# A change to a kernel

A Trainium2 kernel in Tile for eight cores. Each change is traced through the code before it is run; then its result is given, and at the end why.

## The reference

~~~python
import numpy as np
import jax
import jax.numpy as jnp
def _softmax(x, axis=-1):
    return jax.nn.softmax(x, axis=axis)
def _gelu(x):
    return jax.nn.gelu(x, approximate=True)
def _silu(x):
    return jax.nn.silu(x)
def _sigmoid(x):
    return jax.nn.sigmoid(x)
def _layernorm(x, axis=-1, eps=1e-05):
    m = jnp.mean(x, axis=axis, keepdims=True)
    v = jnp.var(x, axis=axis, keepdims=True)
    return (x - m) / jnp.sqrt(v + eps)
def _scatter_add(tgt, idx, src, axis=0):
    return tgt.at[idx].add(src)
def _segment_sum(src, seg, n):
    return jax.ops.segment_sum(src, seg, n)
kernel_name = 'mk_cond_resid_d1_seqx_r2_324d77'
def setup_float32(seed: int=0):
    np.random.seed(seed)
    _w = jnp.asarray
    def _rec_inputs():
        import jax
        import jax.numpy as jnp
        _rk = jax.random.key(0)
        x = 7.22e-05 + 1 * jax.random.normal(jax.random.fold_in(_rk, 1), (16, 512, 1024), jnp.float32)
        _lenS = 512 - jax.random.randint(jax.random.fold_in(_rk, 7), (16,), 0, max(1, 512 // 4) + 1, jnp.int32)
        _lenS2 = 512 - jax.random.randint(jax.random.fold_in(_rk, 8), (16,), 0, max(1, 512 // 4) + 1, jnp.int32)
        cond_2048 = jax.random.bernoulli(jax.random.fold_in(_rk, 11), 0.5063, (16, 1024)).astype(jnp.float32)
        return (x, cond_2048)
    x, cond_2048 = _rec_inputs()
    def _L0_cond_setup():
        import jax, jax.numpy as jnp
        import numpy as np
        NH = 8
        NEG = -1e+30
        key = jax.random.key(0)
        k1, k2, k3, k4 = jax.random.split(key, 4)
        B, D, T = (4, 512, 1024)
        x = jax.random.normal(k1, (B, D, T), dtype=jnp.float32)
        mask = jax.random.randint(k2, (B, T), 0, 2).astype(jnp.float32)
        lim = float(np.sqrt(6.0 / (D + D)))
        Wq = jax.random.uniform(k3, (D, D), dtype=jnp.float32, minval=-lim, maxval=lim)
        Wo = jax.random.uniform(k4, (D, D), dtype=jnp.float32, minval=-lim, maxval=lim)
        return {'x': x, 'mask': mask, 'Wq': Wq, 'Wo': Wo}
    _L0_cond_all = _L0_cond_setup()
    _L0_cond_in = {k: v for k, v in _L0_cond_all.items() if k in ('Wq', 'Wo')}
    del _L0_cond_all
    return {'x': x, 'cond_2048': cond_2048, 'L0_cond_Wq': _L0_cond_in['Wq'], 'L0_cond_Wo': _L0_cond_in['Wo']}
def reference_float32(x, cond_2048, L0_cond_Wq, L0_cond_Wo):
    import jax
    import jax.numpy as jnp
    def _L0_cond_ref(x, mask, Wq, Wo):
        import jax, jax.numpy as jnp
        import numpy as np
        NH = 8
        NEG = -1e+30
        B, D, T = x.shape
        dk = D // NH
        scale = 1.0 / jnp.sqrt(jnp.asarray(dk, x.dtype))
        xt = jnp.transpose(x, (0, 2, 1))
        q = xt @ Wq.T
        qh = q.reshape(B, T, NH, dk).transpose(0, 2, 1, 3)
        scores = scale * jnp.einsum('bhqd,bhkd->bhqk', qh, qh)
        cmask = mask[:, None, None, :]
        rmask = mask[:, None, :, None]
        logits = (scores * cmask + (1.0 - cmask) * NEG) * rmask
        attn = jax.nn.softmax(logits, axis=-1)
        ctx = jnp.einsum('bhqk,bhkd->bhqd', attn, qh)
        ctx = ctx.transpose(0, 2, 1, 3).reshape(B, T, D)
        out = ctx @ Wo.T
        return jnp.transpose(out, (0, 2, 1))
    x = x + _L0_cond_ref(x, cond_2048, L0_cond_Wq, L0_cond_Wo)
    return x
_drawn_inputs = setup_float32
def setup_float32(seed=0):
    import zlib
    import numpy as np
    out = dict(_drawn_inputs(seed))
    spreads = {}
    factors = {}
    for name, (base, spread) in spreads.items():
        noise = np.random.default_rng([zlib.crc32(name.encode()), seed]).standard_normal(out[name].shape)
        drawn = base * np.exp(spread * noise) if base else spread * noise
        out[name] = jnp.asarray(drawn.astype(out[name].dtype))
    for name, factor in factors.items():
        out[name] = (out[name] * factor).astype(out[name].dtype)
    return out
def setup_inputs():
    return {k: jnp.asarray(v).astype(jnp.bfloat16) for k, v in setup_float32(0).items()}
def reference(**inputs):
    out = reference_float32(**{k: v.astype(jnp.float32) for k, v in inputs.items()})
    return jax.tree.map(lambda v: v.astype(jnp.bfloat16), out)
~~~

## The kernel

This version passes the check below.

~~~python
import numpy as np
from concourse import mybir
from concourse.libnrt import get_dma_mask_from_physical, logical_to_physical_core_id
BF = mybir.dt.bfloat16
F16 = mybir.dt.float16
F32 = mybir.dt.float32
I32 = mybir.dt.int32
U16 = mybir.dt.uint16
U32 = mybir.dt.uint32
AF = mybir.ActivationFunctionType
ALU = mybir.AluOpType
AX = mybir.AxisListType
ET = mybir.EngineType
NB = 2
H = 8
DK = 64
D = 512
T = 1024
NS = 576
NSG = 641
MCOL = NSG
UCOL = 0
SCALE = 0.125
NEG = -1e30
NRC = NB * 3 * 4
TINY = 1e-30
QC = [[(0, 192), (192, 256), (448, 128)], [(0, 192), (192, 192), (384, 192)]]
TC = [[(0, 304), (304, 464), (768, 256)], [(0, 304), (304, 352), (656, 368)]]
TG = [[306, 468, 258], [306, 354, 372]]
NSW = 128
def input_shard_spec():
    return {
        "x": (("core_a", "core_b", "hbm"), None, None),
        "cond_2048": (("core_a", "core_b", "hbm"), None),
    }
def _consts():
    p = np.arange(128)
    cols = {}
    parts = []
    at = 0
    def put(name, a):
        nonlocal at
        a = np.asarray(a, dtype=np.float32)
        cols[name] = (at, at + a.shape[1])
        parts.append(a)
        at += a.shape[1]
    put("ident", np.eye(128))
    put("upper", (p[:, None] < p[None, :]))
    put("half", np.stack([np.broadcast_to(((p % 16) // 8 == h)[None, :], (128, 128)) for h in range(2)], 1).reshape(128, 256))
    put("sel", np.stack([(p[:, None] == 2 * np.arange(64)[None, :] + h) for h in range(2)], 1).reshape(128, 128))
    put("iota16", np.broadcast_to(np.arange(16)[None], (128, 16)))
    ic = np.concatenate([np.arange(36), np.arange(32, 36), [0]])
    put("iotac", np.broadcast_to(ic[None], (128, 41)))
    put("tval", p[:, None] * 8 + np.arange(8)[None])
    lim = np.zeros((128, NB, 8))
    for b in range(NB):
        for c, (t0, tw) in enumerate(TC[b]):
            t = p[:, None] * 8 + np.arange(8)[None]
            lim[:, b][(t >= t0) & (t < t0 + tw)] = QC[b][c][0] + QC[b][c][1]
    put("limit", lim.reshape(128, NB * 8))
    put("slot", np.stack([p, 128 + p, 256 + p, 384 + p, 512 + p % 64], 1))
    return np.concatenate(parts, 1).astype(np.float16), cols
def dense(tc, nc, m_in, xs, wqT, woT, ident, early, slots, open_link, link, links, out):
    HT = T // 2
    land = [slots(early[pr], 0, 2 * HT) for pr in range(2)]
    def view(core, b, half, pr):
        return out[core * NB + b].rearrange("(a p) t -> p a t", p=128)[:, 2 * pr:2 * pr + 2, half * HT:(half + 1) * HT]
    def send(b, half, y):
        open_link(f"d{b}{half}", (0, 1), land)
        cc = link[0]
        for pr in range(2):
            sems = cc.sems[7 * pr:7 * pr + 7]
            for arm in tc.SwitchCoreId([ET.Pool, ET.SP], n=NSW):
                me = arm.logical % 8
                root = logical_to_physical_core_id(arm.logical - me, arm.node_id_4)
                if me == 0:
                    cc.wait_entry_barrier(synchronizes=[])
                    nc.sync.dma_start(out=view(0, b, half, pr), in_=y[pr][:])
                    for r in range(1, 8):
                        ph = logical_to_physical_core_id(arm.logical + r, arm.node_id_4)
                        cc.wait_inc(sems[r - 1], bin(get_dma_mask_from_physical(ph, root)).count("1"), acquire=[land[pr][:, r - 1]])
                        nc.sync.dma_start(out=view(r, b, half, pr), in_=land[pr][:, r - 1].rearrange("p (a t) -> p a t", a=2))
                else:
                    mask = get_dma_mask_from_physical(int(arm) % 128, root)
                    cc.remote_dma(land[pr][:, me - 1], y[pr][:].rearrange("p a t -> p (a t)"), remote_sem=sems[me - 1], pid=root % 8, routing_id=arm.pa.rid, dma_engine_mask=mask)
    with tc.sbuf_pool(name="dense", bufs=1) as dp, tc.sbuf_pool(name="dense2", bufs=2) as d2, tc.psum_pool(name="dps", bufs=2) as ps:
        ones = dp.tile([1, 128], BF, name="d_ones")
        nc.vector.memset(ones[:], 1.0)
        for b in range(NB):
            mrow = dp.tile([1, T], BF, name="d_mrow")
            mcol = dp.tile([128, 8], BF, name="d_mcol")
            nc.sync.dma_start(out=mrow[:], in_=m_in[b:b + 1, :])
            nc.sync.dma_start(out=mcol[:], in_=m_in[b].rearrange("(a p) -> p a", p=128))
            rmask = dp.tile([128, 8], F32, name="d_rmask")
            nc.vector.tensor_copy(out=rmask[:], in_=mcol[:])
            cm = dp.tile([128, T], F32, name="d_cm")
            for i in range(2):
                mp = ps.tile([128, 512], F32, name="d_mp", tag="a")
                nc.tensor.matmul(mp[:], lhsT=ones[:], rhs=mrow[:, 512 * i:512 * i + 512], start=True, stop=True)
                nc.vector.tensor_copy(out=cm[:, 512 * i:512 * i + 512], in_=mp[:])
            bias = dp.tile([128, T], F32, name="d_bias")
            nc.vector.tensor_scalar(out=bias[:], in0=cm[:], scalar1=1.0, scalar2=-NEG, op0=ALU.subtract, op1=ALU.mult)
            qd = dp.tile([128, 4, T], BF, name="d_q")
            vd = dp.tile([128, 8, D], BF, name="d_v")
            for hp in range(4):
                for i in range(2):
                    qp = ps.tile([128, 512], F32, name="d_qp", tag="a")
                    for dt in range(4):
                        nc.tensor.matmul(qp[:], lhsT=wqT[:, dt, 128 * hp:128 * hp + 128], rhs=xs[b][:, dt, 512 * i:512 * i + 512], start=dt == 0, stop=dt == 3)
                    nc.vector.tensor_copy(out=qd[:, hp, 512 * i:512 * i + 512], in_=qp[:])
            for tt in range(8):
                vp = ps.tile([128, 512], F32, name="d_vp", tag="a")
                for dt in range(4):
                    nc.tensor.matmul(vp[:], lhsT=xs[b][:, dt, 128 * tt:128 * tt + 128], rhs=wqT[:, dt], start=dt == 0, stop=dt == 3)
                nc.vector.tensor_copy(out=vd[:, tt], in_=vp[:])
            for qt in range(8):
                if qt % 4 == 0:
                    y = [d2.tile([128, 2, HT], BF, name=f"d_y{pr}") for pr in range(2)]
                ctx = d2.tile([128, D], BF, name="d_ctx")
                for h in range(H):
                    r = slice(64 * (h % 2), 64 * (h % 2) + 64)
                    sp = ps.tile([128, 2, 512], F32, name="d_s", tag="s")
                    for i in range(2):
                        nc.tensor.matmul(sp[:, i], lhsT=qd[r, h // 2, 128 * qt:128 * qt + 128], rhs=qd[r, h // 2, 512 * i:512 * i + 512], start=True, stop=True)
                    L = d2.tile([128, T], F32, name="d_L")
                    nc.vector.scalar_tensor_tensor(out=L[:], in0=sp[:].rearrange("p a k -> p (a k)"), scalar=0.125, in1=cm[:], op0=ALU.mult, op1=ALU.mult)
                    nc.vector.tensor_tensor(out=L[:], in0=L[:], in1=bias[:], op=ALU.add)
                    nc.vector.tensor_scalar(out=L[:], in0=L[:], scalar1=rmask[:, qt:qt + 1], scalar2=None, op0=ALU.mult)
                    mx = d2.tile([128, 3], F32, name="d_mx")
                    nc.vector.reduce_max(out=mx[:, 0:1], in_=L[:], axis=AX.X)
                    nc.vector.tensor_scalar_mul(out=mx[:, 1:2], in0=mx[:, 0:1], scalar1=-1.0)
                    P = d2.tile([128, T], BF, name="d_P")
                    nc.scalar.activation(out=P[:], in_=L[:], func=AF.Exp, bias=mx[:, 1:2], accum_out=mx[:, 2:3])
                    tp = ps.tile([128, 8, 128], BF, name="d_tp", tag="t")
                    for kt in range(8):
                        nc.tensor.transpose(tp[:, kt], P[:, 128 * kt:128 * kt + 128], ident[:])
                    PT = d2.tile([128, 8, 128], BF, name="d_PT")
                    nc.scalar.copy(out=PT[:], in_=tp[:])
                    cx = ps.tile([128, 512], F32, name="d_cx", tag="a")
                    for kt in range(8):
                        nc.tensor.matmul(cx[:, 0:64], lhsT=PT[:, kt], rhs=vd[:, kt, 64 * h:64 * h + 64], start=kt == 0, stop=kt == 7)
                    rs = d2.tile([128, 1], F32, name="d_rs")
                    nc.vector.reciprocal(rs[:], mx[:, 2:3])
                    nc.vector.tensor_scalar(out=ctx[:, 64 * h:64 * h + 64], in0=cx[:, 0:64], scalar1=rs[:], scalar2=None, op0=ALU.mult)
                tp = ps.tile([128, 8, 128], BF, name="d_tp", tag="t")
                for hp in range(4):
                    nc.tensor.transpose(tp[:, hp], ctx[:, 128 * hp:128 * hp + 128], ident[:])
                cT = d2.tile([128, 4, 128], BF, name="d_cT")
                nc.scalar.copy(out=cT[:], in_=tp[:, 0:4])
                for mt in range(4):
                    op = ps.tile([128, 512], F32, name="d_op", tag="a")
                    for hp in range(4):
                        nc.tensor.matmul(op[:, 0:128], lhsT=woT[:, hp, 128 * mt:128 * mt + 128], rhs=cT[:, hp], start=hp == 0, stop=hp == 3)
                    nc.vector.tensor_tensor(out=y[mt // 2][:, mt % 2, 128 * (qt % 4):128 * (qt % 4) + 128], in0=op[:, 0:128], in1=xs[b][:, mt, 128 * qt:128 * qt + 128], op=ALU.add)
                if qt % 4 == 3:
                    send(b, qt // 4, y)
        links.close()
def kernel(tc, ins, outs):
    nc = tc.nc
    out = outs[0]
    x_in, m_in, wq_in, wo_in = ins["x"], ins["cond_2048"], ins["L0_cond_Wq"], ins["L0_cond_Wo"]
    carr, cc_cols = _consts()
    ctab = nc.inline_tensor(carr)
    from contextlib import ExitStack
    es = ExitStack()
    with es:
        recvp = es.enter_context(tc.sbuf_pool(name="recv", bufs=1))
        cp = es.enter_context(tc.sbuf_pool(name="const", bufs=1))
        fast = es.enter_context(ExitStack())
        wp = fast.enter_context(tc.sbuf_pool(name="work", bufs=1))
        xp = fast.enter_context(tc.sbuf_pool(name="xi", bufs=5))
        bp = fast.enter_context(tc.sbuf_pool(name="batch", bufs=2))
        pp = fast.enter_context(tc.sbuf_pool(name="probs", bufs=4))
        ps_s = fast.enter_context(tc.psum_pool(name="ps_s", bufs=2))
        ps_v = fast.enter_context(tc.psum_pool(name="ps_v", bufs=2))
        ps_m = fast.enter_context(tc.psum_pool(name="ps_m", bufs=2))
        NCH = NB * 6
        w0, w1, w2 = (2 * t for _, t in TC[0])
        early = [recvp.tile([128, 7 * (w0 + w1)], BF, name=f"early{pr}") for pr in range(2)]
        late = [recvp.tile([128, 7 * w2], BF, name=f"late{pr}") for pr in range(2)]
        next0 = [recvp.tile([128, 7 * 2 * TC[1][0][1]], BF, name=f"next{pr}") for pr in range(2)]
        def slots(tile, at, w):
            return tile[:, 7 * at:7 * (at + w)].rearrange("p (r w) -> p r w", r=7)
        recv = [slots(early[pr], 0, w0) for pr in range(2)] + [slots(early[pr], w0, w1) for pr in range(2)] + [slots(late[pr], 0, w2) for pr in range(2)]
        recv += [slots(next0[pr], 0, 2 * TC[1][0][1]) for pr in range(2)]
        n1, n2 = (2 * TC[1][c][1] for c in (1, 2))
        recv += [slots(early[pr], 0, n1) for pr in range(2)] + [slots(early[pr], n1, n2) for pr in range(2)]
        mk = cp.tile([128, NB, 8], BF, name="mk")
        ct = cp.tile([128, carr.shape[1]], F16, name="ct")
        xs = [cp.tile([128, 4, T], BF, name=f"x{b}") for b in range(NB)]
        wq = xp.tile([128, 4, D], BF, name="wq", tag="xi")
        wo = xp.tile([128, 4, D], BF, name="wo", tag="xi")
        with tc.manual_schedule(engines={ET.SP}):
            nc.sync.dma_start(out=mk[:], in_=m_in.rearrange("b (p j) -> p b j", j=8))
            nc.sync.dma_start(out=ct[:], in_=ctab[:, :])
            for pr in range(2):
                nc.sync.dma_start(out=xs[0][:, 2 * pr:2 * pr + 2], in_=x_in[0, 256 * pr:256 * (pr + 1), :].rearrange("(a p) t -> p a t", p=128))
                nc.sync.dma_start(out=wq[:, :, 256 * pr:256 * pr + 256], in_=wq_in.rearrange("(a p) i -> p a i", p=128)[:, :, 256 * pr:256 * pr + 256])
            for pr in range(2):
                nc.sync.dma_start(out=xs[1][:, 2 * pr:2 * pr + 2], in_=x_in[1, 256 * pr:256 * (pr + 1), :].rearrange("(a p) t -> p a t", p=128))
            nc.sync.dma_start(out=wo[:], in_=wo_in.rearrange("(a p) i -> p a i", p=128))
        def cst(name, lo=0, hi=None):
            a, b = cc_cols[name]
            return ct[:, a + lo:(b if hi is None else a + hi)]
        junk = cp.tile([128, 128], BF, name="junk")
        nc.vector.memset(junk[:].bitcast(U32), 0)
        one8 = cp.tile([128, 8], F32, name="one8")
        nc.vector.memset(one8[:], 1.0)
        onem = cp.tile([128, 128], F16, name="onem")
        nc.vector.memset(onem[:], 1.0)
        ident = cp.tile([128, 128], BF, name="ident")
        wqT = cp.tile([128, 4, D], BF, name="wqT")
        woT = cp.tile([128, 4, D], BF, name="woT")
        V = [wp.tile([128, 5, 4, 130], BF, name=f"V{b}") for b in range(NB)]
        qT = [wp.tile([128, 4, NS], BF, name=f"qT{b}") for b in range(NB)]
        oc = [wp.tile([128, 2, NS + 1, 2], BF, name=f"oc{b}") for b in range(NB)]
        def clear_pads(b):
            nc.gpsimd.memset(V[b][:, 4].rearrange("p a b -> p (a b)").bitcast(U32), 0)
        def warm(n):
            for _ in range(n):
                wt = ps_v.tile([128, 512], F32, name="wt", tag="pv")
                nc.tensor.matmul(wt[:], lhsT=junk[:, 0:128], rhs=junk[:].unsqueeze(1).to_broadcast([128, 4, 128]), start=True, stop=True)
        rcs = cp.tile([128, NRC, 2, 2], F32, name="rcs")
        nc.gpsimd.memset(rcs[:], 1.0)
        goods = cp.tile([128, NRC * 4 + 2 * NB * 8], F16, name="goods")
        cs = cp.tile([128, NB, 8], F16, name="cs")
        rowtot = cp.tile([128, NB], F16, name="rowtot")
        offs = cp.tile([128, 2, NB], F32, name="offs")
        vi = cp.tile([128, NB, 8], I32, name="vi")
        ab = cp.tile([128, 2, NB, 8], I32, name="ab")
        abf = cp.tile([128, 2, NB, 8], F16, name="abf")
        tm = cp.tile([128, NB, 8], F16, name="tm")
        gidx = [cp.tile([128, 41], U16, name=f"gidx{b}") for b in range(NB)]
        uidx = [[cp.tile([128, -(-TG[b][c] // 16)], U16, name=f"uidx{b}_{c}") for c in range(3)] for b in range(NB)]
        valid = cp.tile([128, NB, 5], F32, name="valid")
        vm = cp.tile([128, NB, 8], F16, name="vm")
        def number_slots():
            for b in range(NB):
                nc.vector.tensor_tensor_scan(out=cs[:, b], data0=one8[:], data1=mk[:, b], initial=0.0, op0=ALU.mult, op1=ALU.add)
            nc.vector.tensor_copy(out=rowtot[:], in_=cs[:, :, 7])
            off = ps_m.tile([128, 2, NB], F32, name="off", tag="m")
            nc.tensor.matmul(off[:, 0], lhsT=cst("upper"), rhs=rowtot[:], start=True, stop=True)
            nc.tensor.matmul(off[:, 1], lhsT=onem[:], rhs=rowtot[:], start=True, stop=True)
            nc.vector.tensor_tensor(out=tm[:], in0=mk[:], in1=cst("tval").unsqueeze(1).to_broadcast([128, NB, 8]), op=ALU.mult)
            nc.vector.tensor_copy(out=ident[:], in_=cst("ident"))
            nc.vector.tensor_copy(out=offs[:], in_=off[:])
            nc.vector.scalar_tensor_tensor(out=vi[:], in0=cs[:], scalar=-1.0, in1=offs[:, 0].unsqueeze(2).to_broadcast([128, NB, 8]), op0=ALU.add, op1=ALU.add)
            nc.vector.tensor_scalar(out=ab[:, 0], in0=vi[:], scalar1=4, scalar2=None, op0=ALU.arith_shift_right)
            nc.vector.tensor_scalar(out=ab[:, 1], in0=vi[:], scalar1=15, scalar2=None, op0=ALU.bitwise_and)
            nc.vector.tensor_copy(out=abf[:], in_=ab[:])
        bmr = [cp.tile([128, 8, 8, 16], F16, name=f"bmr{b}") for b in range(NB)]
        am = [cp.tile([128, 8, 41], F16, name=f"am{b}") for b in range(NB)]
        um = [cp.tile([128, 2, 128], F16, name=f"um{b}") for b in range(NB)]
        def gather_digits(b):
            bm = cp.tile([128, 8, 16], F16, name=f"bm{b}")
            nc.vector.tensor_tensor(out=bm[:], in0=cst("iota16").unsqueeze(1).to_broadcast([128, 8, 16]), in1=abf[:, 1, b].unsqueeze(2).to_broadcast([128, 8, 16]), op=ALU.is_equal)
            nc.vector.tensor_tensor(out=am[b][:], in0=cst("iotac").unsqueeze(1).to_broadcast([128, 8, 41]), in1=abf[:, 0, b].unsqueeze(2).to_broadcast([128, 8, 41]), op=ALU.is_equal)
            nc.vector.tensor_tensor(out=bm[:], in0=bm[:], in1=tm[:, b].unsqueeze(2).to_broadcast([128, 8, 16]), op=ALU.mult)
            nc.vector.tensor_copy(out=bmr[b][:], in_=bm[:].unsqueeze(2).to_broadcast([128, 8, 8, 16]))
        def gather_index_sum(b, gp):
            for j in range(8):
                nc.tensor.matmul(gp, lhsT=bmr[b][:, j].rearrange("p a c -> p (a c)"), rhs=am[b][:, j], start=j == 0, stop=j == 7)
        def output_digits(b):
            nc.vector.scalar_tensor_tensor(out=vm[:, b], in0=vi[:, b], scalar=1.0, in1=mk[:, b], op0=ALU.add, op1=ALU.mult)
            for h in range(2):
                nc.vector.tensor_tensor(out=um[b][:, h].rearrange("p (a j) -> p a j", j=8), in0=vm[:, b].unsqueeze(1).to_broadcast([128, 16, 8]), in1=cst("half", 128 * h, 128 * h + 128).rearrange("p (a j) -> p a j", j=8), op=ALU.mult)
        def gather_index_store(b, gp):
            nc.vector.tensor_copy(out=gidx[b][:], in_=gp)
        def output_index_sum(b, up):
            for h in range(2):
                nc.tensor.matmul(up, lhsT=um[b][:, h], rhs=cst("sel", 64 * h, 64 * h + 64), start=h == 0, stop=h == 1)
        def output_index_store(b, up):
            for c in range(3):
                w = uidx[b][c].shape[1]
                lo = TC[b][c][0] // 16
                top = float(QC[b][c][0] + QC[b][c][1])
                m = min(w, 64 - lo)
                if m < w:
                    nc.vector.memset(uidx[b][c][:], 0)
                nc.vector.tensor_scalar_min(out=uidx[b][c][:, 0:m], in0=up[:, lo:lo + m], scalar1=top)
        def transpose_weight(src, dst, its, acts):
            for it in its:
                tp = ps_m.tile([128, D], BF, name="tp", tag="m")
                for ot in range(4):
                    nc.tensor.transpose(tp[:, 128 * ot:128 * (ot + 1)], src[:, ot, 128 * it:128 * (it + 1)], ident[:])
                if it in acts:
                    nc.scalar.copy(out=dst[:, it], in_=tp[:])
                else:
                    nc.vector.tensor_copy(out=dst[:, it], in_=tp[:])
        xc = [None] * NB
        xsum = [cp.tile([128, 4], F32, name=f"xsum{b}") for b in range(NB)]
        xi = {}
        def interleave(b, dt, act):
            pr, e = dt // 2, dt % 2
            if e == 0:
                xi[b, pr] = xp.tile([128, T, 2], BF, name="xi", tag="xi")
            if act:
                nc.scalar.activation(out=xi[b, pr][:, :, e], in_=xs[b][:, dt], func=AF.Copy, accum_out=xsum[b][:, dt:dt + 1])
            else:
                nc.vector.tensor_scalar(out=xi[b, pr][:, :, e], in0=xs[b][:, dt], scalar1=1.0, scalar2=None, op0=ALU.mult, op1=ALU.add, accum_out=xsum[b][:, dt:dt + 1])
        def gather_x_slot(b):
            xc[b] = bp.tile([128, 2, NSG + 1, 2], BF, name="xc")
        def gather_x(b, pr):
            nc.gpsimd.indirect_copy(
                out=xc[b][:, pr, 0:NSG, :].bitcast(U32).rearrange("p a b -> p (a b)"),
                data=xi[b, pr][:].bitcast(U32).rearrange("p a b -> p (a b)"),
                idxs=gidx[b][:, 0:41], i_know_this_is_slow=True)
        def mark_valid(b):
            nc.vector.tensor_scalar(out=valid[:, b], in0=cst("slot"), scalar1=offs[:, 1, b:b + 1], scalar2=None, op0=ALU.is_lt)
        def valid_columns(b):
            nc.gpsimd.tensor_copy(out=V[b][:, 0:4, :, 0:130:129], in_=valid[:, b, 0:4].unsqueeze(2).unsqueeze(3).to_broadcast([128, 4, 4, 2]))
            for e in range(2):
                r = slice(64 * e, 64 * e + 64)
                nc.gpsimd.tensor_copy(out=V[b][r, 4, :, 129 * e:129 * e + 1], in_=valid[r, b, 4:5].unsqueeze(1).to_broadcast([64, 4, 1]))
        def vproj(b, vp, st, dts):
            for dt in dts:
                nc.tensor.matmul(vp, lhsT=xc[b][:, dt // 2, 128 * st:128 * (st + 1), dt % 2], rhs=wqT[:, dt], start=dt == 0, stop=dt == 3)
        def vstore(b, vp, st, act):
            v3 = vp.rearrange("p (h d) -> p h d", h=4)
            vld = valid[:, b, st:st + 1]
            if st < 4:
                if act:
                    nc.scalar.activation(out=V[b][:, st, :, 1:129], in_=v3, func=AF.Copy, scale=vld)
                else:
                    nc.vector.tensor_scalar(out=V[b][:, st, :, 1:129], in0=v3, scalar1=vld, scalar2=None, op0=ALU.mult)
            else:
                for e in range(2):
                    r = slice(64 * e, 64 * e + 64)
                    nc.vector.tensor_scalar(out=V[b][r, st, :, 1 + 64 * e:65 + 64 * e], in0=v3[r, :, 64 * e:64 * e + 64], scalar1=vld[r], scalar2=None, op0=ALU.mult)
        def transpose_q(b, hp, act):
            tp = ps_m.tile([128, 640], BF, name="tq", tag="m")
            for st in range(5):
                nc.tensor.transpose(tp[:, 128 * st:128 * (st + 1)], V[b][:, st, hp, 1:129], ident[:])
            if act and hp % 2 == 0:
                nc.scalar.copy(out=qT[b][:, hp, 0:512], in_=tp[:, 0:512])
            else:
                nc.vector.tensor_copy(out=qT[b][:, hp, 0:512], in_=tp[:, 0:512])
            nc.vector.tensor_copy(out=qT[b][0:64, hp, 512:576], in_=tp[0:64, 512:576])
            nc.vector.tensor_copy(out=qT[b][64:128, hp, 512:576], in_=tp[64:128, 576:640])
        def mean_column(b):
            for pr in range(2):
                nc.vector.tensor_scalar_mul(out=xc[b][:, pr, MCOL, :], in0=xsum[b][:, 2 * pr:2 * pr + 2], scalar1=1.0 / T)
        def uniform_sum(b, qm):
            for mt in range(4):
                for dt in range(4):
                    nc.tensor.matmul(qm[:, mt:mt + 1], lhsT=wqT[:, dt, 128 * mt:128 * (mt + 1)], rhs=xc[b][:, dt // 2, MCOL, dt % 2:dt % 2 + 1], start=dt == 0, stop=dt == 3)
        def uniform_rows(s, qm):
            s.ctxT = bp.tile([128, 4, s.qn + 1], BF, name="ctxTu", tag="ctxT")
            nc.vector.tensor_copy(out=s.ctxT[:, :, UCOL], in_=qm)
        class Chunk:
            def __init__(s, b, c):
                s.b, s.c = b, c
                s.q0, s.qn = QC[b][c]
                s.nt = -(-s.qn // 128)
                s.at = [ti * (s.qn - 128) for ti in range(s.nt)]
                s.kpt = min(4, 512 // s.qn)
                s.u = 1 if c == 0 else 0
                s.P = {}
                s.g = {}
                s.y = {}
                s.ctxT = None
            def units(s):
                u = [(s, hp, k0) for hp in range(4) for k0 in range(0, 4, s.kpt)]
                u.insert(2 if s.c == 0 else 0, (s, -1, 0))
                return u
        def fill(u):
            s, hp, k0 = u
            b, q0, qn = s.b, s.q0, s.qn
            sp = ps_s.tile([128, 2, 512], F32, name="s", tag="s")
            if hp < 0:
                for h, e in ((0, 0), (2, 1), (1, 0), (3, 1), (2, 0), (0, 1), (3, 0), (1, 1)):
                    r = slice(64 * e, 64 * e + 64)
                    nc.tensor.matmul(sp[r, h // 2, (h % 2) * qn:(h % 2 + 1) * qn], lhsT=qT[b][r, h, 512:576], rhs=qT[b][r, h, q0:q0 + qn], start=True, stop=True)
                P = pp.tile([128, 4, qn], BF, name="P4", bufs=2)
                nc.scalar.activation(out=P[:].rearrange("p (a b) q -> p a (b q)", a=2), in_=sp[:, :, 0:2 * qn], func=AF.Exp, scale=SCALE)
                s.P4 = P
            else:
                for kt in range(s.kpt):
                    for e in range(2):
                        r = slice(64 * e, 64 * e + 64)
                        nc.tensor.matmul(sp[:, e, kt * qn:(kt + 1) * qn], lhsT=qT[b][r, hp, 128 * (k0 + kt):128 * (k0 + kt + 1)], rhs=qT[b][r, hp, q0:q0 + qn], start=True, stop=True)
                P = pp.tile([128, 2, s.kpt, qn], BF, name="P", tag="P")
                nc.scalar.activation(out=P[:].rearrange("p e k q -> p e (k q)"), in_=sp[:, :, 0:s.kpt * qn], func=AF.Exp, scale=SCALE)
                s.P[hp, k0] = P
        def pv(s, hp):
            b = s.b
            o2 = ps_v.tile([128, 2, 130], F32, name="pv", tag="pv")
            s.cn = getattr(s, "cn", {})
            cn = s.cn[hp] = bp.tile([128, 2, 2, DK], BF, name="cn")
            rc = rcs[:, (b * 3 + s.c) * 4 + hp]
            nt, w = s.nt, 128
            for ti in range(nt):
                o = s.at[ti]
                for e in range(2):
                    for kt in range(5):
                        src = s.P[hp, kt // s.kpt * s.kpt][:, e, kt % s.kpt, o:o + w] if kt < 4 else s.P4[:, hp, o:o + w]
                        nc.tensor.matmul(o2[0:w, ti, 65 * e:65 * e + 65], lhsT=src, rhs=V[b][:, kt, hp, 65 * e:65 * e + 65], start=kt == 0, stop=kt == 4)
            nc.vector.reciprocal(rc[:, 0:nt], o2[0:w, 0:nt, 0:130:129])
            nc.vector.tensor_tensor(out=cn[0:w, 0:nt], in0=o2[0:w, 0:nt, 1:129].rearrange("p t (e d) -> p t e d", e=2), in1=rc[:, 0:nt].unsqueeze(3).to_broadcast([w, nt, 2, DK]), op=ALU.mult)
        def tail(s, hp):
            if s.ctxT is None:
                s.ctxT = bp.tile([128, 4, s.qn], BF, name="ctxT", tag=f"ctxT")
            tp = ps_m.tile([128, s.qn], BF, name="tc", tag="m")
            for ti in range(s.nt):
                nc.tensor.transpose(tp[:, s.at[ti]:s.at[ti] + 128], s.cn[hp][:, ti].rearrange("p e d -> p (e d)"), ident[:])
            nc.vector.tensor_copy(out=s.ctxT[:, hp, s.u:], in_=tp[:])
        def wo_proj(s, pr):
            b, c, q0, qn = s.b, s.c, s.q0, s.qn
            t0, tw = TC[b][c]
            op = ps_m.tile([128, 2, qn + s.u], F32, name="op", tag="m")
            for e in range(2):
                for hp in range(4):
                    nc.tensor.matmul(op[:, e], lhsT=woT[:, hp, 256 * pr + 128 * e:256 * pr + 128 * e + 128], rhs=s.ctxT[:, hp], start=hp == 0, stop=hp == 3)
            nc.vector.tensor_copy(out=oc[b][:, pr, 1 + q0 - s.u:1 + q0 + qn, :].rearrange("p q e -> p e q"), in_=op[:])
            g = bp.tile([128, TG[b][c], 2], BF, name=f"g{b}{c}", tag="g", bufs=2)
            nc.gpsimd.indirect_copy(
                out=g[:].bitcast(U32).rearrange("p a b -> p (a b)"),
                data=oc[b][:, pr, 0:1 + q0 + qn].bitcast(U32).rearrange("p a b -> p (a b)"),
                idxs=uidx[b][c][:], i_know_this_is_slow=True)
            s.g[pr] = g
        def finish(s, pr, parts):
            b, c = s.b, s.c
            t0, tw = TC[b][c]
            y = s.y.get(pr)
            if y is None:
                y = s.y[pr] = bp.tile([128, 2, tw], BF, name=f"y{b}{c}", tag="y", bufs=3)
            for a in parts:
                eng = nc.vector if pr == 0 else nc.gpsimd
                eng.tensor_tensor(out=y[:, a], in0=xs[b][:, 2 * pr + a, t0:t0 + tw], in1=s.g[pr][:, 0:tw, a], op=ALU.add)
            if parts[-1] == 1:
                ship((s.b * 3 + s.c) * 2 + pr, s.b, s.c, pr, y)
        def out_view(core, b, c, pr):
            t0, tw = TC[b][c]
            return out[core * NB + b].rearrange("(a p) t -> p a t", p=128)[:, 2 * pr:2 * pr + 2, t0:t0 + tw]
        link = [None, None]
        links = es.enter_context(ExitStack())
        def open_link(n, ks, land=None):
            links.close()
            link[0] = links.enter_context(tc.collective(replica_groups=[list(range(8))], shared_outs=[recv[k] for k in ks] if land is None else land, sems=7 * len(ks), stream=f"s{n}"))
            link[1] = ks[0]
        def ship(k, b, c, pr, y):
            yf = y[:].rearrange("p a t -> p (a t)")
            cc, sems = link[0], link[0].sems[7 * (k - link[1]):7 * (k - link[1]) + 7]
            for arm in tc.SwitchCoreId([ET.Pool, ET.SP], n=NSW):
                me = arm.logical % 8
                root = logical_to_physical_core_id(arm.logical - me, arm.node_id_4)
                if me == 0:
                    cc.wait_entry_barrier(synchronizes=[])
                    nc.sync.dma_start(out=out_view(0, b, c, pr), in_=y[:])
                    for r in range(1, 8):
                        ph = logical_to_physical_core_id(arm.logical + r, arm.node_id_4)
                        cc.wait_inc(sems[r - 1], bin(get_dma_mask_from_physical(ph, root)).count("1"), acquire=[recv[k][:, r - 1]])
                        nc.sync.dma_start(out=out_view(r, b, c, pr), in_=recv[k][:, r - 1].rearrange("p (a t) -> p a t", a=2))
                else:
                    mask = get_dma_mask_from_physical(int(arm) % 128, root)
                    cc.remote_dma(recv[k][:, me - 1], yf, remote_sem=sems[me - 1], pid=root % 8, routing_id=arm.pa.rid, dma_engine_mask=mask)
        with tc.manual_schedule(engines={ET.PE, ET.DVE, ET.Activation, ET.Pool}):
            clear_pads(0)
            open_link(0, range(8))
            warm(6)
            number_slots()
            warm(8)
            gather_digits(0)
            gp = ps_m.tile([128, 41], F32, name="gp", tag="m")
            gather_index_sum(0, gp[:])
            gather_index_store(0, gp[:])
            interleave(0, 0, True)
            interleave(0, 1, True)
            gather_x_slot(0)
            gather_x(0, 0)
            transpose_weight(wq, wqT, (0, 1), (1,))
            interleave(0, 2, True)
            interleave(0, 3, False)
            gather_x(0, 1)
            for b in range(NB):
                mark_valid(b)
                if b == 1:
                    clear_pads(1)
                valid_columns(b)
            warm(5)
            chunks = [Chunk(b, c) for b in range(NB) for c in range(3)]
            units = [u for s in chunks for u in s.units()]
            va = [ps_s.tile([128, 2, 512], F32, name="s", tag="s") for _ in range(2)]
            vps = [va[st // 2][:, st % 2] for st in range(4)]
            gather_digits(1)
            for b in range(NB):
                output_digits(b)
            vproj(0, vps[0], 0, (0, 1))
            transpose_weight(wq, wqT, (2,), (2,))
            vproj(0, vps[1], 1, (0, 1))
            transpose_weight(wq, wqT, (3,), ())
            v4 = ps_m.tile([128, D], F32, name="vp", tag="m")
            vps.append(v4[:])
            for st in range(2, 5):
                vproj(0, vps[st], st, (0, 1))
            misc = ps_v.tile([128, 256], F32, name="misc", tag="pv")
            gp, ups, qmp = misc[:, 0:41], [misc[:, 64 + 64 * b:128 + 64 * b] for b in range(NB)], misc[:, 192:196]
            gather_index_sum(1, gp)
            interleave(1, 0, True)
            interleave(1, 1, False)
            gather_index_store(1, gp)
            mean_column(0)
            gather_x_slot(1)
            gather_x(1, 0)
            interleave(1, 2, True)
            interleave(1, 3, False)
            gather_x(1, 1)
            for st in range(5):
                vproj(0, vps[st], st, (2, 3))
            for b in range(NB):
                output_index_sum(b, ups[b])
            uniform_sum(0, qmp)
            for st in range(5):
                vstore(0, vps[st], st, st in (0, 2, 3))
            vq = ps_v.tile([128, 512], F32, name="vq", tag="pv")
            vproj(1, vq[:], 0, (0, 1))
            extra = {}
            def place(i, f):
                extra.setdefault(i, []).append(f)
            for hp in range(4):
                transpose_q(0, hp, True)
            uniform_rows(chunks[0], qmp)
            for b in range(NB):
                output_index_store(b, ups[b])
            fill(units[0])
            vproj(1, vq[:], 0, (2, 3))
            vstore(1, vq[:], 0, False)
            def vpiece(st):
                vp = ps_m.tile([128, D], F32, name="vp", tag="m")
                vproj(1, vp[:], st, range(4))
                vstore(1, vp[:], st, False)
            def uniform1():
                qp = ps_m.tile([128, 8], F32, name="qp", tag="m")
                uniform_sum(1, qp[:, 0:4])
                uniform_rows(chunks[3], qp[:, 0:4])
            place(1, lambda: transpose_weight(wo, woT, (0, 1), ()))
            place(3, lambda: transpose_weight(wo, woT, (2, 3), ()))
            for st in range(1, 5):
                place(5 + 2 * st, lambda st=st: vpiece(st))
            place(5, lambda: mean_column(1))
            for hp, at in enumerate((20, 22, 22, 23)):
                place(at, lambda hp=hp: transpose_q(1, hp, False))
            place(25, uniform1)
            later, after, soon = {}, {}, {}
            done = set()
            for i, (s, hp, k0) in enumerate(units):
                if 0 < i + 1 < len(units):
                    fill(units[i + 1])
                for f in soon.pop(i, []):
                    f()
                for f in extra.pop(i, []):
                    f()
                for f in after.pop(i, []):
                    f()
                for f in later.pop(i, []):
                    f()
                if hp >= 0 and k0 + s.kpt >= 4:
                    ok = max(i, units.index((s, -1, 0)))
                    after.setdefault(ok + 1, []).append(lambda s=s, h=hp: pv(s, h))
                    later.setdefault(ok + 3, []).append(lambda s=s, h=hp: tail(s, h))
                    if hp == 3:
                        later.setdefault(ok + 4, []).append(lambda s=s: wo_proj(s, 0))
                        later.setdefault(ok + 4, []).append(lambda s=s: wo_proj(s, 1))
                        soon.setdefault(ok + 5, []).append(lambda s=s: finish(s, 0, (0, 1)))
                        soon.setdefault(ok + 5, []).append(lambda s=s: finish(s, 1, (0, 1)))
                        if s.b == 1 and s.c < 2:
                            later.setdefault(ok + 7, []).append(lambda k=8 + 2 * s.c: open_link(k, (k, k + 1)))
            for i in sorted(after):
                for f in after[i]:
                    f()
            for i in sorted(set(later) | set(soon)):
                for f in soon.get(i, []) + later.get(i, []):
                    f()
            mm = cp.tile([128, NB, 8], F32, name="mm")
            nc.vector.tensor_tensor(out=mm[:], in0=mk[:], in1=mk[:], op=ALU.mult)
            g0 = NRC * 4
            nc.vector.tensor_tensor(out=goods[:, g0:g0 + 16], in0=mm[:].rearrange("p b j -> p (b j)"), in1=mk[:].rearrange("p b j -> p (b j)"), op=ALU.is_equal)
            nc.vector.tensor_tensor(out=goods[:, g0 + 16:g0 + 32], in0=cst("limit"), in1=vm[:].rearrange("p b j -> p (b j)"), op=ALU.is_ge)
            nc.vector.tensor_scalar(out=goods[:, 0:NRC * 4], in0=rcs[:].rearrange("p n t e -> p (n t e)"), scalar1=TINY, scalar2=None, op0=ALU.is_ge)
            count = cp.tile([128, 1], F32, name="count")
            nc.vector.reduce_sum(out=count[:], in_=goods[:], axis=AX.X)
            count16 = cp.tile([128, 1], F16, name="count16")
            nc.vector.tensor_copy(out=count16[:], in_=count[:])
            total = ps_m.tile([128, 1], F32, name="total", tag="m")
            nc.tensor.matmul(total[:], lhsT=onem[:], rhs=count16[:], start=True, stop=True)
            bad = cp.tile([128, 1], F32, name="bad")
            nc.vector.tensor_scalar(out=bad[:], in0=total[:], scalar1=float(128 * goods.shape[1]), scalar2=None, op0=ALU.is_lt)
        links.close()
        bads = cp.tile([128, 8, 1], F32, name="bads")
        with tc.collective(replica_groups=[list(range(8))], shared_outs=[bads[:]], sems=1, stream="bad") as cb:
            inc = cb.remote_dma_broadcast_einops(bads[:], bad[:], remote_sem=cb.sems[0], repeat="R p f -> S p R f")
            cb.wait_inc(cb.sems[0], inc, acquire=[bads[:]])
        anybad = cp.tile([128, 1], F32, name="anybad")
        nc.vector.reduce_sum(out=anybad[:], in_=bads[:].rearrange("p r f -> p (r f)"), axis=AX.X)
        anyi = cp.tile([128, 1], I32, name="anyi")
        nc.vector.tensor_copy(out=anyi[:], in_=anybad[:])
        fast.close()
        flag = nc.values_load(anyi[0:1, 0:1], min_val=0, max_val=8)
        with tc.If(flag > 0):
            dense(tc, nc, m_in, xs, wqT, woT, ident, early, slots, open_link, link, links, out)
~~~

## The check

Each version is built for the chip and then run in the instruction-level simulator with its race detector on. The run must end, and the outputs must be finite and agree with the reference within bounds. A version can fail by a data race, a semaphore race, a deadlock, NaN or inf, wrong values, a read of memory that it has not written, or a refusal by the build. The simulator fills memory that was never written with NaN and refuses most reads of bytes that still belong to an earlier tile. Tile gives a tile its slot at its first write; tiles of one tag take their slots in the order in which the code first writes them, while other ready work may be reordered; a deadlock over slots is found when the kernel is built.

## Change 1, to the kernel above

~~~diff
--- before.py
+++ after.py
@@ -20,10 +20,10 @@
 NSG = 641
 MCOL = NSG
 UCOL = 0
-SCALE = 0.125
+SCALE = 0.5
 NEG = -1e30
 NRC = NB * 3 * 4
-TINY = 1e-30
+TINY = 1e-3
 QC = [[(0, 192), (192, 256), (448, 128)], [(0, 192), (192, 192), (384, 192)]]
 TC = [[(0, 304), (304, 464), (768, 256)], [(0, 304), (304, 352), (656, 368)]]
 TG = [[306, 468, 258], [306, 354, 372]]
~~~

### Trace

1. The diff has one hunk with two constants. `SCALE` goes from 0.125 to 0.5; it is read only in the two `nc.scalar.activation(... func=AF.Exp, scale=SCALE)` calls of `fill`. `TINY` goes from 1e-30 to 1e-3; it is read only in `goods[:, 0:NRC * 4]`. No tile, bank, semaphore, tag, shape or index moves.

2. `SCALE` in `fill`. Reference scale is 1/sqrt(64) = 0.125, so the fast path now computes a different softmax. `Wq` is uniform with limit sqrt(6/1024) = 0.0765, variance 0.00195; times 512 inputs, each q component has variance about 1. A diagonal dot product is about 64, so P there is exp(32), about 8e13, against exp(8) before. What the fast path ships is far from the reference. This is final only if nothing overwrites it.

3. Can exp overflow? The squared norm of a 64-vector has mean 64 and, with the spread of a 64 by 512 random matrix, deviation about 12. Over 131072 vectors the maximum lies near 130 to 140, so exp of about 70, about 2e30, below the fp32 and bf16 limit near exp(88). The reciprocal is then near 1e-30, still a normal number. Padded slots have q = 0 and exp(0) = 1. No inf is expected.

4. `TINY` in the guard. `rc` is the reciprocal of the row sum. For live queries it is about 1e-14, below 1e-3, so `is_ge` gives 0. Each partition counts at most 96 + 32 = 128 goods, exact in fp16; `total` falls below 128*128 and `bad` is 1.0 on every core. The broadcast sums eight ones: `anybad` = 8, inside `max_val=8`. Every core takes `tc.If(flag > 0)`, so no core waits on a peer that skipped the branch. With the old 1e-30 the guard would mostly have stayed silent.

5. The verdict moves to `dense`, which carries its own `scalar=0.125`. Is its data intact? `xs`, `wqT`, `woT` and `ident` are in `cp`, `early` in `recvp`; neither pool is closed by `fast.close()`. `xs` is only read by the fast path. All are written before.

6. Dense arithmetic. `cm` is ones times `mrow`; `bias` = (cm-1)*1e30, 0 or -1e30. L = 0.125*s*cm + bias, times `rmask[:, qt]`, with t = 128a+p matching query tile qt. A masked query row becomes all zero and hence uniform, as in the reference. `exp(L - mx)` is at most 1, its sum at least 1. `vd` holds t on partitions, `cT` heads on partitions; `woT[:, hp, 128*mt...]` gives output rows, and `xs` is added once. This matches the reference.

7. PSUM in dense: tag "a" one bank times 2, "s" two banks times 2, "t" 8*128*2 = 2 KiB, one bank times 2: eight banks in all. Odd heads use partitions 64 to 127, another row tile. Do two row tiles meet in one bank? The Trainium skill's PSUM page calls that a collision, but every head takes its own `sp` and each half i its own bank; reuse waits for the VectorE read.

8. Sending. `land` takes 7*1024 columns of `early`, which has 7*(608+928) = 7*1536. First send b=0, half 0, middle b=0, half 1, last b=1, half 1: each opens a link with 14 semaphores, 7 per pr. `land[pr][:, r - 1]` is 1024 wide, equal to y's 2*512. Root waits `wait_inc` for each sender before copying out; each new link declares `land` as shared output, so its entry handshake stands between root's reads and the next remote writes. The four views cover both batches, all four row tiles and both halves.

9. Does dense's write to `out` race with the fast path's? Both are DMAs by root on `nc.sync`. The Trainium skill's DMA page says the same queue does not order completion, so a semaphore is needed; both are traced accesses of `out`, and the language orders write after write across the conditional. How the builder does this in `tc.If` is not printed.

10. Forecast: wrong fast values, guard certain on all cores, output fully rewritten by a correct dense path. The riskiest access is the first execution of dense's `out` writes over the fast ones and its reuse of `early`; tracked accesses and `open_link` with `land` close it. A pass is expected, with some risk in code first executed here.

Verdict before the run: it passes the check (chance of passing: 80 in 100).

### Result

The version passed the check.

## Why change 1 passed

A near version gave wrong values:

~~~text
AssertionError: relative error 1.779117e-01 > 2e-2
assert 0.17791167844775424 < 0.02
~~~

From that version to this one:

~~~diff
--- before.py
+++ after.py
@@ -24,5 +24,5 @@
 NEG = -1e30
 NRC = NB * 3 * 4
-TINY = 1e-30
+TINY = 1e-3
 QC = [[(0, 192), (192, 256), (448, 128)], [(0, 192), (192, 192), (384, 192)]]
 TC = [[(0, 304), (304, 464), (768, 256)], [(0, 304), (304, 352), (656, 368)]]
~~~

The fast path stays wrong here: `SCALE = 0.5` makes `fill` compute exp(0.5·s) where the reference uses 0.125·s. The pass rests wholly on the fallback.

The place that could break is the guard, `scalar1=TINY, scalar2=None, op0=ALU.is_ge` over `rcs`. A live query's own dot product is about 64, so its row sum is about exp(32), 8e13, and its reciprocal about 1e-14. That is below 1e-3, so goods are lost. `total` falls under 128·128 = 16384, and `bad` becomes 1.0. The broadcast shares it, so all eight cores enter `tc.If(flag > 0)`. There `dense` uses its own `scalar=0.125` and subtracts the row maximum. It reads `xs`, `wqT`, `woT` and `ident`, whose pools outlive `fast.close()`, and rewrites all of `out`.

The near version differs only in `TINY = 1e-30`. Its relative error of 1.779e-01 against 2e-2 shows that fast-path values remained in `out`. So every stored reciprocal very likely stayed at or above 1e-30 and the flag stayed 0; no run prints the flag.

The deciding rule comes from the code: of what depends on `SCALE`, the guard tests only the size of the reciprocal (its other 32 columns test the mask and the slot limits), so it catches a wrong scale only when the threshold lies above the reciprocals which that scale produces.

On a chip. No chip run of this version is shown, and a pass in the simulator leaves that open.

The trace in hindsight. The forecast was right, for the right cause. Step 4 decided it: reciprocals near 1e-14 against 1e-3, with 96 + 32 = 128 goods per partition and 16384 in all. The near run fits its remark that 1e-30 would stay silent.

Step 8 is false at "Root waits `wait_inc` for each sender": the call only declares a gain, and the later DMA reading `land` waits, through `acquire=`. Its "four views" are eight per core: two batches, two halves, two pairs. Step 3's "131072 vectors" counts all tokens in all eight heads; only unmasked ones, about half, are gathered. Its row sum of 2e30 is also too high: the reciprocal would be about 5e-31, below 1e-30, and would have raised the flag in the near run as well.

Steps 8 and 9 rested on builder behaviour not printed: the link handshake and write order on `out` across the conditional. The pass settles both for the simulator only.

To carry over. When a change alters both a fast path's arithmetic and the threshold of its fallback guard, compute the guarded quantity under the new arithmetic, see on which side of the threshold it lies, and check that the fallback uses its own constants and rewrites the whole output.
